# Rebalancing of the attention block's five engine streams: weight loads moved to the sync queue, and the feed-forward gating, normalisation, value and QK-split work moved to other slots of the 16-slot step

A Trainium2 kernel in raw Bass, reviewed for correctness before it was run.

## The reference

~~~python
import numpy as np
import jax
import jax.numpy as jnp
def _softmax(x, axis=-1):
    return jax.nn.softmax(x, axis=axis)
def _gelu(x):
    return jax.nn.gelu(x, approximate=True)
def _silu(x):
    return jax.nn.silu(x)
def _sigmoid(x):
    return jax.nn.sigmoid(x)
def _layernorm(x, axis=-1, eps=1e-05):
    m = jnp.mean(x, axis=axis, keepdims=True)
    v = jnp.var(x, axis=axis, keepdims=True)
    return (x - m) / jnp.sqrt(v + eps)
def _scatter_add(tgt, idx, src, axis=0):
    return tgt.at[idx].add(src)
def _segment_sum(src, seg, n):
    return jax.ops.segment_sum(src, seg, n)
kernel_name = 'mk_seq_preln_d1_jaxref_r4_775e1c'
def setup_inputs(seed: int=0):
    np.random.seed(seed)
    _w = jnp.asarray
    def _L0_attn_setup():
        import jax, jax.numpy as jnp
        import numpy as np
        MAX_W, MIN_W = (120, 24)
        key = jax.random.key(seed)
        ks = jax.random.split(key, 11)
        B, S, D, H = (2, 512, 256, 16)
        hd = D // H
        s = 1.0 / float(np.sqrt(D))
        return {'x': jax.random.normal(ks[0], (B, S, D), jnp.float32), 'alpha': jnp.float32(0.1), 'Wq': jax.random.normal(ks[1], (D, D), jnp.float32) * s, 'bq': jnp.zeros((D,), jnp.float32), 'Wk': jax.random.normal(ks[2], (D, D), jnp.float32) * s, 'bk': jnp.zeros((D,), jnp.float32), 'Wv': jax.random.normal(ks[3], (D, D), jnp.float32) * s, 'bv': jnp.zeros((D,), jnp.float32), 'W_o': jax.random.normal(ks[4], (H, hd, hd), jnp.float32), 'Wfc': jax.random.normal(ks[5], (D, D), jnp.float32) * s, 'bfc': jnp.zeros((D,), jnp.float32)}
    _L0_attn_in = _L0_attn_setup()
    def _L0_ffn_setup():
        import jax, jax.numpy as jnp
        import numpy as np
        DIM = 256
        HID = 512
        OUT = 256
        NE = 8
        TOPK = 2
        def _xavier(key, shape):
            fan_in, fan_out = (shape[-2], shape[-1])
            lim = jnp.sqrt(6.0 / (fan_in + fan_out))
            return jax.random.uniform(key, shape, jnp.float32, -lim, lim)
        key = jax.random.key(seed)
        ks = jax.random.split(key, 8)
        X = jax.random.normal(ks[0], (4, 256, DIM), jnp.float32)
        W1 = _xavier(ks[1], (NE, DIM, HID))
        W3 = _xavier(ks[2], (NE, DIM, HID))
        W2 = _xavier(ks[3], (NE, HID, OUT))
        b1 = jnp.zeros((NE, HID), jnp.float32)
        b3 = jnp.zeros((NE, HID), jnp.float32)
        b2 = jnp.zeros((NE, OUT), jnp.float32)
        Wg = _xavier(ks[4], (DIM, NE))
        bg = jnp.zeros((NE,), jnp.float32)
        Wf = _xavier(ks[5], (OUT, OUT))
        bf = jnp.zeros((OUT,), jnp.float32)
        return {'X': X, 'W1': W1, 'b1': b1, 'W3': W3, 'b3': b3, 'W2': W2, 'b2': b2, 'Wg': Wg, 'bg': bg, 'Wf': Wf, 'bf': bf}
    _L0_ffn_in = _L0_ffn_setup()
    _d = {'L0_attn_x': _L0_attn_in['x'], 'L0_attn_alpha': _L0_attn_in['alpha'], 'L0_attn_Wq': _L0_attn_in['Wq'], 'L0_attn_bq': _L0_attn_in['bq'], 'L0_attn_Wk': _L0_attn_in['Wk'], 'L0_attn_bk': _L0_attn_in['bk'], 'L0_attn_Wv': _L0_attn_in['Wv'], 'L0_attn_bv': _L0_attn_in['bv'], 'L0_attn_W_o': _L0_attn_in['W_o'], 'L0_attn_Wfc': _L0_attn_in['Wfc'], 'L0_attn_bfc': _L0_attn_in['bfc'], 'L0_ffn_W1': _L0_ffn_in['W1'], 'L0_ffn_b1': _L0_ffn_in['b1'], 'L0_ffn_W3': _L0_ffn_in['W3'], 'L0_ffn_b3': _L0_ffn_in['b3'], 'L0_ffn_W2': _L0_ffn_in['W2'], 'L0_ffn_b2': _L0_ffn_in['b2'], 'L0_ffn_Wg': _L0_ffn_in['Wg'], 'L0_ffn_bg': _L0_ffn_in['bg'], 'L0_ffn_Wf': _L0_ffn_in['Wf'], 'L0_ffn_bf': _L0_ffn_in['bf']}
    _x0 = _d['L0_attn_x']
    _d['L0_attn_x'] = jax.random.normal(jax.random.fold_in(jax.random.key(seed), 1), (16, 512, 256), dtype=_x0.dtype)
    del _x0
    return _d
def reference(L0_attn_x, L0_attn_alpha, L0_attn_Wq, L0_attn_bq, L0_attn_Wk, L0_attn_bk, L0_attn_Wv, L0_attn_bv, L0_attn_W_o, L0_attn_Wfc, L0_attn_bfc, L0_ffn_W1, L0_ffn_b1, L0_ffn_W3, L0_ffn_b3, L0_ffn_W2, L0_ffn_b2, L0_ffn_Wg, L0_ffn_bg, L0_ffn_Wf, L0_ffn_bf):
    def _L0_attn_ref(x, alpha, Wq, bq, Wk, bk, Wv, bv, W_o, Wfc, bfc):
        import jax, jax.numpy as jnp
        import numpy as np
        MAX_W, MIN_W = (120, 24)
        B, S, D = x.shape
        H, hd, _ = W_o.shape
        fluct = jnp.abs(x[:, -1] - x[:, -2])
        a = jax.nn.sigmoid(alpha)
        ewma_prev = fluct[0, 0]
        signal = a * fluct.mean() + (1.0 - a) * ewma_prev
        scale = jax.nn.sigmoid(signal)
        w = jnp.floor(MIN_W + (MAX_W - MIN_W) * scale).astype(jnp.int32)
        half = w // 2
        q = (x @ Wq + bq).reshape(B, S, H, hd).transpose(0, 2, 1, 3)
        k = (x @ Wk + bk).reshape(B, S, H, hd).transpose(0, 2, 1, 3)
        v = (x @ Wv + bv).reshape(B, S, H, hd).transpose(0, 2, 1, 3)
        inv_sqrt = 1.0 / float(np.sqrt(hd))
        scores = jnp.einsum('bhqd,bhkd->bhqk', q, k) * inv_sqrt
        idx = jnp.arange(S)
        band = jnp.abs(idx[:, None] - idx[None, :]) <= half
        scores = jnp.where(band[None, None], scores, -1e+30)
        attn = jax.nn.softmax(scores, axis=-1)
        out = jnp.einsum('bhqk,bhkd->bhqd', attn, v)
        out = jnp.einsum('bhqd,hdk->bhqk', out, W_o)
        out = out.transpose(0, 2, 1, 3).reshape(B, S, D)
        return out @ Wfc + bfc
    def _L0_ffn_ref(X, W1, b1, W3, b3, W2, b2, Wg, bg, Wf, bf):
        import jax, jax.numpy as jnp
        import numpy as np
        DIM = 256
        HID = 512
        OUT = 256
        NE = 8
        TOPK = 2
        def _xavier(key, shape):
            fan_in, fan_out = (shape[-2], shape[-1])
            lim = jnp.sqrt(6.0 / (fan_in + fan_out))
            return jax.random.uniform(key, shape, jnp.float32, -lim, lim)
        gating = jax.nn.softmax(X @ Wg + bg, axis=-1)
        top_k_indices = jnp.argsort(gating, axis=-1)[..., -TOPK:]
        h1 = jnp.einsum('bsd,edh->bseh', X, W1) + b1
        h3 = jnp.einsum('bsd,edh->bseh', X, W3) + b3
        h = jax.nn.silu(h1 * h3)
        expert_outputs = jnp.einsum('bseh,eho->bseo', h, W2) + b2
        topk_out = jnp.take_along_axis(expert_outputs, top_k_indices[..., None], axis=2)
        topk_w = jnp.take_along_axis(gating, top_k_indices, axis=-1)
        mixed = jnp.sum(topk_w[..., None] * topk_out, axis=2)
        return mixed @ Wf + bf
    x = L0_attn_x
    x = x + _L0_attn_ref(_layernorm(x, axis=-1), L0_attn_alpha, L0_attn_Wq, L0_attn_bq, L0_attn_Wk, L0_attn_bk, L0_attn_Wv, L0_attn_bv, L0_attn_W_o, L0_attn_Wfc, L0_attn_bfc)
    x = x + _L0_ffn_ref(_layernorm(x, axis=-1), L0_ffn_W1, L0_ffn_b1, L0_ffn_W3, L0_ffn_b3, L0_ffn_W2, L0_ffn_b2, L0_ffn_Wg, L0_ffn_bg, L0_ffn_Wf, L0_ffn_bf)
    return x
_drawn_inputs = setup_inputs
def setup_inputs(seed=0):
    import zlib
    import numpy as np
    out = dict(_drawn_inputs(seed))
    spreads = {'L0_attn_bq': (0.0, 0.1),
     'L0_attn_bk': (0.0, 0.8),
     'L0_attn_bv': (0.0, 0.1),
     'L0_attn_bfc': (0.0, 0.1),
     'L0_ffn_b1': (0.0, 0.339),
     'L0_ffn_b3': (0.0, 0.34),
     'L0_ffn_b2': (0.0, 0.1),
     'L0_ffn_bg': (0.0, 0.313),
     'L0_ffn_bf': (0.0, 0.1)}
    factors = {}
    for name, (base, spread) in spreads.items():
        noise = np.random.default_rng([zlib.crc32(name.encode()), seed]).standard_normal(out[name].shape)
        drawn = base * np.exp(spread * noise) if base else spread * noise
        out[name] = jnp.asarray(drawn.astype(out[name].dtype))
    for name, factor in factors.items():
        out[name] = (out[name] * factor).astype(out[name].dtype)
    return out
~~~

## The kernel before

This version passed the check below.

Parts that the change does not touch are left out, as marked.

~~~python
import numpy as np
import concourse.bass as bass
from concourse import mybir
from contextlib import ExitStack
F32 = mybir.dt.float32
F16 = mybir.dt.float16
BF16 = mybir.dt.bfloat16
I32 = mybir.dt.int32
U32 = mybir.dt.uint32
U16 = mybir.dt.uint16
ALU = mybir.AluOpType
ACT = mybir.ActivationFunctionType
AX = mybir.AxisListType
P = 128
B, S, D, H, HD = 16, 512, 256, 16, 16
MAX_W, MIN_W = 120, 24
HALF_MAX = MAX_W // 2
NT = S // P
NC = D // P
PAIRS = H // 2
QUADS = H // 4
WIN = P + 2 * HALF_MAX
EPS = 1e-5
NE, HID, TOPK = 8, 512, 2
FT = 512
NB = FT // P
KC = HID // P
TOKENS = B * S
REGION = TOKENS + FT
META = 8
M_TOKEN, M_GATES, M_FIRST = 0, 2, 6
ROW = 2 * D + META
NOWHERE = 1 << 20
NEG = -1e30
BOUND = 1.01 * float(np.sqrt(D * P))
W_TINY = 2.0 ** -30
X_SCALE = 2.0 ** 10
W_TOP = 2.0 ** 14
QK_TOP = 2.0 ** 11
M_SCALE = 2.0 ** 14
M_WQ, M_WK, M_WV, M_BQ, M_BK = range(5)
M_EB = 5
N_MAG = M_EB + 2 * NE
N_MATS, MAT = 3, NC * HID
# ... lines 45 to 91 left out
JOBS = shared_bank_jobs()
LOOP_FIRST, LOOP_TRIPS = 2, 4
JOBS_PER_TWO = JOBS[("D", LOOP_FIRST + 2, 0)] - JOBS[("D", LOOP_FIRST, 0)]
# ... lines 95 to 100 left out
def filled(eng, s_full, stage, b, k):
    if exists(b):
        bank, _, value = job(stage, b, k)
        eng.wait_ge(s_full[bank], value)
def taken(eng, s_free, stage, b, k):
    if exists(b):
        bank, _, value = job(stage, b, k)
        wait(eng, s_free[bank], value)
def pipeline(eng, lead, step):
    lead()
# ... lines 111 to 115 left out
    for i in range(LOOP_FIRST + 2 * LOOP_TRIPS, B):
        step(Batch(0, i))
def exists(b):
    return not isinstance(b.u, int) or 0 <= b.c < B
def is_expert(b):
    return not isinstance(b.u, int) or 0 <= b.c < NE
def build_setup(nc, io, keep):
    with ExitStack() as ctx:
        def sb(name, shape, dt=F32):
            return ctx.enter_context(nc.sbuf_tensor(name, shape, dt))
        def sem(name):
            return ctx.enter_context(nc.semaphore(name))
# ... lines 128 to 153 left out
        p_w2t = ctx.enter_context(nc.psum_tensor("p_w2t", [P, 2, NC, HID], F32))
        p_w2f = ctx.enter_context(nc.psum_tensor("p_w2f", [P, 2, KC, D], F32))
# ... lines 156 to 163 left out
        LOADS = 16 * 17
        @block.sync
        def _(sp):
# ... lines 167 to 198 left out
            for e in range(NE):
                if e + 2 < NE:
                    load_w2(e + 2)
                sp.wait_ge(s_wfc, e + 1)
                sp.dma_start(io["w2f"][e], w2f[e % 2][:].rearrange("p c d -> p (c d)")).then_inc(s_w2f[e % 2], 16)
            sp.wait_ge(s_ld, LOADS)
            sp.wait_ge(s_wo, 16 * H)
# ... lines 206 to 234 left out
        def _(act):
            act.wait_ge(s_exp, 1)
            nc.scalar.activation(sg[:, 1:2], sg[:, 0:1], ACT.Exp, scale=-1.0).then_inc(s_exped, 1)
            for e in range(NE):
                if e == 4:
                    act.wait_ge(s_exp, 2)
                    nc.scalar.activation(sg[:, 5:6], sg[:, 4:5], ACT.Exp, scale=-1.0).then_inc(s_exped, 1)
                act.wait_ge(s_wt, e + 1)
                nc.scalar.activation(w2_t[e % 2][:], p_w2t[:, e % 2], ACT.Copy).then_inc(s_wtc, 1)
                act.wait_ge(s_wf, e + 1)
                if e >= 2:
                    act.wait_ge(s_w2f[e % 2], 16 * (e // 2))
                nc.scalar.activation(w2f[e % 2][:], p_w2f[:, e % 2], ACT.Copy).then_inc(s_wfc, 1)
        @block.tensor
        def _(pe):
# ... lines 250 to 381 left out
def build_attention(nc, io, keep):
    with ExitStack() as ctx:
        def sb(name, shape, dt=F32):
            return ctx.enter_context(nc.sbuf_tensor(name, shape, dt))
        def pb(name, shape, dt=F32):
            return ctx.enter_context(nc.psum_tensor(name, shape, dt))
        def sem(name):
            return ctx.enter_context(nc.semaphore(name))
# ... lines 390 to 433 left out
        qk_dram = nc.dram_tensor("qk_dram", [2, 2, 2, D, S], F16, kind="Internal").ap()
# ... lines 435 to 451 left out
        STACK_DMAS = 14
        HALF = PAIRS // 2
# ... lines 454 to 456 left out
        def _(sp):
            def load_x(b):
                wait(sp, s_xn, (b + -2).count(1, 0))
                sp.dma_start(xt[b.par][:], io["x"][b.number()].rearrange("(t p) d -> p t d", p=P)).then_inc(s_x[b.par], 16)
            def load_residual(b):
                taken(sp, s_free, "D", b + -1, 1)
                sp.dma_start(x_res[:], io["x"][b.number()].rearrange("(t p) d -> p t d", p=P)).then_inc(s_xres, 16)
            def stage(b):
                sp.wait_ge(s_qk, b.count(4, 3))
                for part, src in enumerate((qk_hi, qk_lo)):
                    sp.dma_start(qk_dram[b.par, part].rearrange("w (m p) s -> p (w m) s", p=P), src[:]).then_inc(s_stage, 16)
            def stack(b, half):
                wait(sp, s_st, (b + -2).count(16, 8 * half + 7))
                done, pairs = s_stack[half][b.par], slice(HALF * half, HALF * half + HALF)
                for e in range(2):
                    p0 = 64 * e + 3 * HD
                    sp.dma_start(qs[b.par][p0:p0 + 1, pairs, :], io["const_rows"][0:1, pairs, :]).then_inc(done, 16)
                sp.wait_ge(s_stage, b.count(32, 31))
                for e in range(2):
                    for term, (qp, kp) in enumerate(((0, 0), (1, 0), (0, 1))):
                        p0 = 64 * e + HD * term
                        for w, part, dst in ((0, qp, qs[b.par][p0:p0 + HD, pairs, :]), (1, kp, ks[b.par][p0:p0 + HD, e, pairs, :])):
                            src = qk_dram[b.par, part, w].rearrange("(pr e d) s -> e d pr s", e=2, d=HD)[e][:, pairs, :]
                            sp.dma_start(dst, src).then_inc(done, 16)
            def store_weights(e):
                sp.wait_ge(s_wlo, e.count(3, 2))
                for part, src in enumerate((w_hi, w_lo)):
                    sp.dma_start(io["w_split"][e.number(), part], src[:].rearrange("p k c -> p (k c)")).then_inc(s_wst, 16)
                sp.dma_start(io["w_mags"][e.number()], w_all[:]).then_inc(s_wst, 16)
            def store_max(b):
                taken(sp, s_free, "M", b, 0)
                for e in range(2):
                    p0 = 64 * e + 3 * HD
                    sp.dma_start(qs[b.par][p0:p0 + 1, :, :], m_rows[PAIRS * e:PAIRS * (e + 1), :]).then_inc(s_mrow[b.par], 16)
            def store(b):
                sp.wait_ge(s_xo, b.count(1, 0))
                sp.dma_start(io["out"][b.number()].rearrange("(t p) d -> p t d", p=P), x2[:]).then_inc(s_x2st, 16)
            def lead():
                for p in range(2):
# ... lines 496 to 498 left out
                            pairs = slice(HALF * half, HALF * half + HALF)
                            sp.dma_start(ks[p][p0:p0 + 1, e, pairs, :], io["const_rows"][1:2, pairs, :]).then_inc(s_stack[half][p], 16)
                load_x(Batch(0, 0))
                load_x(Batch(0, 1))
                for b in range(2):
                    stage(Batch(0, b))
                    for half in range(2):
                        stack(Batch(0, b), half)
                    load_x(Batch(0, b + 2))
                store_max(Batch(0, 0))
                stage(Batch(0, 2))
            def step(i):
                load_residual(i)
                if exists(i + 4):
                    load_x(i + 4)
                if exists(i + 2):
                    stack(i + 2, 0)
                if exists(i + -1):
                    store(i + -1)
                if exists(i + 1):
                    store_max(i + 1)
                if exists(i + 3):
                    stage(i + 3)
                if exists(i + 2):
                    stack(i + 2, 1)
# ... lines 524 to 531 left out
        def _(pool):
# ... lines 533 to 537 left out
            def split_qk(b):
                for k in range(4):
                    taken(pool, s_free, "QK", b, k)
                    nc.gpsimd.tensor_tensor(qk_lo[:, k, :], qf[:, k, :], qk_hi[:, k, :], ALU.subtract).then_inc(s_qk, 1)
            def place(b):
                runs = keep["runs"]
# ... lines 544 to 572 left out
            def scatter(b, j):
                for t in range(NT):
                    nc.gpsimd.indirect_dma_start(out=io["routed"], out_offset=bass.IndirectOffsetOnAxis(
                        ap=slots[b.par][:, j, t:t + 1], axis=0), in_=rows[b.par][:, t, :].bitcast(U16), in_offset=None).then_inc(s_scat, 16)
            def all_magnitudes(e):
                pool.drain()
                wait_on_tick(nc, pool, keep["tick"], 0, s_wmag, e.count(3, 2))
# ... lines 580 to 582 left out
            def low_weights(e, k):
                pool.wait_ge(s_whi, e.count(3, k))
                nc.gpsimd.tensor_tensor(w_lo[:, k, :], w_mat[:, k, :], w_hi[:, k, :], ALU.subtract).then_inc(s_wlo, 1)
            def residual_out(b):
                pool.wait_ge(s_x2n, b.count(1, 0))
                nc.gpsimd.tensor_tensor(x2[:], x2[:], keep["bf_row"][:, None, :].to_broadcast([P, NT, D]), ALU.add).then_inc(s_xo, 1)
            def residual_bias(b):
                pool.wait_ge(s_xres, b.count(16, 15))
                nc.gpsimd.tensor_tensor(x_res[:], x_res[:], keep["bfc_row"][:, None, :].to_broadcast([P, NT, D]), ALU.add).then_inc(s_res, 1)
            def second_norm(b):
                pool.wait_ge(s_mv2, b.count(1, 0))
                rstd(var2, rs2).then_inc(s_rs2, 1)
            def low_rows(b):
                pool.wait_ge(s_hi2, b.count(1, 0))
                nc.gpsimd.tensor_tensor(rows[b.par][:, :, D:2 * D], x2n[:], rows[b.par][:, :, 0:D], ALU.subtract).then_inc(s_lo2, 1)
            def lead():
                for b in range(3):
                    norm(Batch(0, b))
                    split_qk(Batch(0, b))
            def step(i):
                before = exists(i + -1)
                expert = i + -2
                if before:
                    second_norm(i + -1)
                    low_rows(i + -1)
                if exists(i + -2):
                    place(i + -2)
                    scatter(i + -2, 0)
                if exists(i + 3):
                    norm(i + 3)
                if is_expert(expert):
                    all_magnitudes(expert)
                if exists(i + -2):
                    scatter(i + -2, 1)
                residual_bias(i)
                if before:
                    residual_out(i + -1)
                if is_expert(expert):
                    low_weights(expert, 0)
                    low_weights(expert, 1)
                if exists(i + 3):
                    split_qk(i + 3)
                if is_expert(expert):
                    low_weights(expert, 2)
                if isinstance(i.u, int) and i.c == B - 1:
                    second_norm(i)
                    for b in (i + -1, i):
                        if b.c == i.c:
                            low_rows(b)
                            residual_out(b)
                        place(b)
                        for j in range(TOPK):
                            scatter(b, j)
            pipeline(pool, lead, step)
            pool.wait_ge(s_scat, 16 * TOPK * NT * B)
        @block.scalar
        def _(act):
            def transposed_hi(b, c):
                if c == 0:
                    filled(act, s_full, "V", b + -2, 1)
                bank, _, full = job("T", b, c)
                act.wait_ge(s_full[bank], full)
                nc.scalar.activation(xh[b.par][:, c, :], p_sh[:, bank, :], ACT.Copy).then_inc(s_xh, 1)
            def scaled_qk(b):
                for k in range(4):
                    bank, _, full = job("QK", b, k)
                    act.wait_ge(s_full[bank], full)
                    if k == 0:
                        wait(act, s_qk, (b + -1).count(4, 3))
                    nc.scalar.activation(qf[:, k, :], p_sh[:, bank, :], ACT.Identity, bias=keep["qk_bias"][:, k:k + 1],
                                         scale=unscale[:, k // 2:k // 2 + 1]).then_inc(s_qf, 1)
            def exps(b, n):
                lo, hi, _ = window(n % NT)
                act.wait_ge(s_st, b.count(16, n))
                wait(act, s_pv, b.count(16, n - 2))
                nc.scalar.activation(probs[n % 2][:, :, 0:hi - lo].rearrange("p (a e) w -> p a e w", a=2),
                                     p_exp[:, :, 0:2 * WIN].rearrange("p a (e w) -> p a e w", e=2)[:, :, :, 0:hi - lo],
                                     ACT.Exp, scale=unscale[:, 3:4]).then_inc(s_pr, 1)
            def maxima(b):
                bank, _, full = job("M", b, 0)
                act.wait_ge(s_full[bank], full)
                wait(act, s_mrow[(b + -1).par], (b + -1).same_parity(32))
                nc.scalar.activation(m_rows[:], p_sh[0:H, bank, :], ACT.Copy, scale=-1.0 / M_SCALE).then_inc(s_free[bank], 1)
            def gate_operand(b, c):
                bank, _, full = job("G", b, c)
                act.wait_ge(s_full[bank], full)
                nc.scalar.activation(xt2[:, c, :], p_sh[:, bank, :], ACT.Copy).then_inc(s_free[bank], 1)
            def high_rows(b):
                act.wait_ge(s_x2n, b.count(1, 0))
                wait(act, s_scat, (b + -2).count(128, 127))
                nc.scalar.activation(rows[b.par][:, :, 0:D], x2n[:], ACT.Copy).then_inc(s_hi2, 1)
            def load_weights(e):
                wait(act, s_wlo, (e + -1).count(3, 2))
                for k, n in enumerate(("W1", "W3")):
                    act.dma_start(w_mat[:, k, :].rearrange("p (c h) -> p c h", c=NC),
                                  io[n][e.number()].rearrange("(c p) h -> p c h", p=P)).then_inc(s_wld, 16)
                act.dma_start(w_mat[:, 2, :], io["w2f"][e.number()]).then_inc(s_wld, 16)
            def squares(e, k):
                if k == 0:
                    act.wait_ge(s_wld, e.count(48, 47))
                    wait(act, s_wst, (e + -1).count(48, 47))
                nc.scalar.activation(w_hi[:, k, :], w_mat[:, k, :], ACT.Square, accum_out=w_mag[:, k:k + 1]).then_inc(s_wmag, 1)
            def scaled_weights(e, k):
                act.drain()
                if k == 0:
                    act.wait_ge(s_winv, e.count(1, 0))
                nc.scalar.activation(w_mat[:, k, :], w_mat[:, k, :], ACT.Copy, scale=w_inv[:, k:k + 1])
            def high_weights(e, k):
                act.drain()
                nc.scalar.activation(w_hi[:, k, :], w_mat[:, k, :], ACT.Copy).then_inc(s_whi, 1)
            def copy_ranks(b):
                bank, _, full = job("R", b, 0)
                act.wait_ge(s_full[bank], full)
                wait(act, s_placed, (b + -1).count(1, 0))
                nc.scalar.activation(ranks[:].rearrange("p a t e -> p (a t e)"), p_sh[:, bank, 0:2 * NT * NE], ACT.Copy).then_inc(s_free[bank], 1)
            def gate_exp(b):
                act.wait_ge(s_lg, b.count(1, 0))
                nc.scalar.activation(ge[:], lg[:], ACT.Exp).then_inc(s_ge, 1)
            def lead():
                for b in range(3):
                    for c in range(NC):
                        transposed_hi(Batch(0, b), c)
                    scaled_qk(Batch(0, b))
                    if b == 1:
                        maxima(Batch(0, 0))
            def step(i):
                for n in range(16):
                    exps(i, n)
                    if is_expert(i + -2):
                        if n == 0:
                            load_weights(i + -2)
                        if n in (5, 6, 7):
                            squares(i + -2, n - 5)
                        if n in (10, 12, 14):
                            scaled_weights(i + -2, n // 2 - 5)
                        if n in (11, 13, 15):
                            high_weights(i + -2, n // 2 - 5)
                    if exists(i + -1):
                        if n == 3:
                            high_rows(i + -1)
                        if n in (5, 6):
                            gate_operand(i + -1, n - 5)
                        if n == 9:
                            gate_exp(i + -1)
                    if exists(i + -2) and n == 4:
                        copy_ranks(i + -2)
                    if exists(i + 3) and n in (12, 13):
                        transposed_hi(i + 3, n - 12)
                if exists(i + 1):
                    maxima(i + 1)
                if exists(i + 3):
                    scaled_qk(i + 3)
                if isinstance(i.u, int) and i.c == B - 1:
                    copy_ranks(i + -1)
                    for c in range(NC):
                        gate_operand(i, c)
                    high_rows(i)
                    gate_exp(i)
                    copy_ranks(i)
            pipeline(act, lead, step)
        @block.vector
        def _(dve):
            def over_experts(x):
                return x[:, :, None].to_broadcast([P, NT, NE])
# ... lines 747 to 766 left out
            def transposed_lo(b, c):
                bank, _, _ = job("T", b, c)
                dve.wait_ge(s_xh, b.count(2, c))
                nc.vector.tensor_tensor(xl[b.par][:, c, :], p_sh[:, bank, :], xh[b.par][:, c, :],
                                        ALU.subtract).then_inc(s_free[bank], 1)
            def high_qk(b, k):
                if k == 0:
                    wait(dve, s_stage, (b + -1).count(32, 31))
                bank, _, _ = job("QK", b, k)
                dve.wait_ge(s_qf, b.count(4, k))
                nc.vector.tensor_scalar(qk_hi[:, k, :], p_sh[:, bank, :], unscale[:, k // 2:k // 2 + 1],
                                        keep["qk_bias"][:, k:k + 1], ALU.mult, ALU.add).then_inc(s_free[bank], 1)
            def weight_scales(e):
                dve.wait_ge(s_wall, e.count(1, 0))
# ... lines 781 to 786 left out
                nc.vector.tensor_scalar(w_inv[:], w_inv[:], W_TOP, None, ALU.mult).then_inc(s_winv, 1)
            def values(b, k):
                if k == 0:
                    wait(dve, s_pv, (b + -2).count(16, 15))
                bank, _, full = job("V", b, k)
                dve.wait_ge(s_full[bank], full)
                for t in range(2):
                    last = nc.vector.scalar_tensor_tensor(
# ... lines 795 to 797 left out
            def row_max(b, n):
# ... lines 799 to 803 left out
                nc.vector.tensor_reduce(
                    out=mx[:, t, 0:H].rearrange("p (e pr) -> p pr e", e=2)[:, 2 * hq:2 * hq + 2, :],
                    in_=p_max[:, :, 0:2 * WIN].rearrange("p a (e w) -> p a e w", e=2)[:, :, :, 0:hi - lo],
                    axis=AX.X, op=ALU.max).then_inc(s_mx, 1)
            def divide(b, hq):
                bank = hq % 2
                dve.drain()
# ... lines 811 to 823 left out
            def residual(b, k):
                if k == 0:
                    dve.wait_ge(s_res, b.count(1, 0))
                    wait(dve, s_x2st, (b + -1).count(16, 15))
                bank, _, full = job("D", b, k)
                dve.wait_ge(s_full[bank], full)
                nc.vector.tensor_tensor(x2[:, 2 * k:2 * k + 2, :], p_sh[:, bank, :].rearrange("p (t d) -> p t d", t=2),
                                        x_res[:, 2 * k:2 * k + 2, :], ALU.add).then_inc(s_free[bank], 1)
            def second_norm(b):
                dve.wait_ge(s_rs2, b.count(1, 0))
                filled(dve, s_full, "G", b + -1, 1)
                wait(dve, s_lo2, (b + -1).count(1, 0))
                normalise(x2n, x2, mv2, rs2).then_inc(s_x2n, 1)
            def logits(b):
                bank, _, full = job("G", b, 2)
                dve.wait_ge(s_full[bank], full)
                nc.vector.scalar_tensor_tensor(lg[:], p_sh[:, bank, 0:NT * NE].rearrange("p (t e) -> p t e", t=NT), 1.0 / X_SCALE,
                                               keep["bg_row"][:, None, :].to_broadcast([P, NT, NE]), ALU.mult, ALU.add).then_inc(s_free[bank], 1)
# ... lines 842 to 852 left out
            def choose(b, j):
                dve.drain()
                if j == 0:
                    wait(dve, s_placed, (b + -1).count(1, 0))
                nc.vector.tensor_reduce(out=gw[j][:], in_=gates[:], axis=AX.X, op=ALU.max)
                dve.drain()
# ... lines 859 to 877 left out
                            values(Batch(0, 0), k)
                        for n in range(16):
                            row_max(Batch(0, 0), n)
                    for c in range(NC):
                        transposed_lo(Batch(0, b), c)
                    for k in range(4):
                        high_qk(Batch(0, b), k)
            def step(i):
                before, after, ahead = exists(i + -1), exists(i + 1), exists(i + 3)
                for n in range(16):
                    if after:
                        row_max(i + 1, n)
                    if before:
                        if n == 0:
                            dve.drain()
                            part_stats(x2, st2)
                        if n == 1:
                            stats(st2, mv2, var2, s_mv2)
                        if n == 3:
                            second_norm(i + -1)
                        if n == 8:
                            logits(i + -1)
                        if n == 10:
                            softmax_gates(i + -1)
                    if exists(i + -2) and n == 2:
                        choose(i + -2, 1)
                    if is_expert(i + -2) and n == 10:
                        weight_scales(i + -2)
                    if after and n in (4, 5):
                        values(i + 1, n - 4)
                    if ahead:
                        if n == 7:
                            norm_part_stats(i + 3)
                        if n == 8:
                            stats(st1, mv1, var1, s_mv1)
                        if n == 9:
                            norm(i + 3)
                        if n in (14, 15):
                            transposed_lo(i + 3, n - 14)
                    if n in (6, 11, 13):
                        divide(i, (6, 11, 13).index(n))
                divide(i, QUADS - 1)
                for k in range(4):
                    if ahead:
                        high_qk(i + 3, k)
                    if k in (1, 2):
                        residual(i, k - 1)
                    if before and k == 1:
                        choose(i + -1, 0)
                if isinstance(i.u, int) and i.c == B - 1:
                    choose(i + -1, 1)
                    part_stats(x2, st2)
                    stats(st2, mv2, var2, s_mv2)
                    second_norm(i)
                    logits(i)
                    softmax_gates(i)
# ... lines 934 to 938 left out
        def _(pe):
            def shared(stage, b, k):
                bank, free, _ = job(stage, b, k)
                wait(pe, s_free[bank], free)
                return bank
            def transposes(stage, b, c, src, ready):
# ... lines 945 to 947 left out
                for t in range(NT):
                    last = nc.tensor.transpose(p_sh[:, bank, P * t:P * t + P], src[:, t, P * c:P * c + P], keep["ident"][:])
                last.then_inc(s_full[bank], 1)
            def project(b, k):
                n, m = "qk"[k // 2], k % 2
# ... lines 953 to 957 left out
                for j, (w, x) in enumerate(terms):
                    for c in range(NC):
                        last = nc.tensor.matmul(p_sh[:, bank, :], w[:, c, P * m:P * m + P], x[b.par][:, c, :],
                                                start=(j == 0 and c == 0), stop=(j == 2 and c == NC - 1))
                last.then_inc(s_full[bank], 1)
            def values(b, k):
                terms = [(xh, keep["wv_hi"]), (xh, keep["wv_lo"]), (xl, keep["wv_hi"])]
                bank = shared("V", b, k)
                for t in range(2 * k, 2 * k + 2):
                    for j, (x, w) in enumerate(terms):
                        for c in range(NC):
                            last = nc.tensor.matmul(p_sh[:, bank, D * (t % 2):D * (t % 2 + 1)], x[b.par][:, c, P * t:P * t + P],
                                                    w[:, c, :], start=(j == 0 and c == 0), stop=(j == 2 and c == NC - 1))
                last.then_inc(s_full[bank], 1)
            def masked_scores(ps, b, n, left, right):
                hq, t = n // NT, n % NT
# ... lines 974 to 982 left out
            def score_for_max(b, n):
                if n % 8 == 0:
                    pe.wait_ge(s_stack[n // 8][b.par], stacked(b))
                wait(pe, s_mx, b.count(16, n - 1))
                masked_scores(p_max, b, n, lambda e, pr: qs[b.par][:, pr, :], lambda e, pr: ks[b.par][:, e, pr, :]).then_inc(s_sc, 1)
            def score_for_exp(b, n):
                if n == 0:
                    pe.wait_ge(s_mrow[b.par], b.same_parity(32))
                wait(pe, s_pr, b.count(16, n - 1))
                masked_scores(p_exp, b, n, lambda e, pr: ks[b.par][:, e, pr, :], lambda e, pr: qs[b.par][:, pr, :]).then_inc(s_st, 1)
            def weigh_values(b, n):
# ... lines 994 to 998 left out
                if t == 0:
                    wait(pe, s_taken, b.count(4, hq - 2))
                pe.wait_ge(s_pr, b.count(16, n))
                for g in range(4):
# ... lines 1003 to 1006 left out
            def transpose_max(b):
                bank = shared("M", b, 0)
                pe.wait_ge(s_mx, b.count(16, 15))
                for t in range(NT):
                    last = nc.tensor.transpose(p_sh[:, bank, P * t:P * t + P], mx[:, t, :], keep["ident"][:])
                last.then_inc(s_full[bank], 1)
            def output(b, k):
                bank = shared("D", b, k)
                if k == 0:
                    pe.wait_ge(s_att, b.count(2, 1))
                for t in (2 * k, 2 * k + 1):
                    for a in range(NC):
                        last = nc.tensor.matmul(p_sh[:, bank, D * (t % 2):D * (t % 2 + 1)], att[:, a, P * t:P * t + P],
                                                keep["wc"][:, a, :], start=(a == 0), stop=(a == NC - 1))
                last.then_inc(s_full[bank], 1)
            def gate_logits(b):
                bank = shared("G", b, 2)
                for c in range(NC):
                    taken(pe, s_free, "G", b, c)
                for t in range(NT):
                    for c in range(NC):
                        last = nc.tensor.matmul(p_sh[:, bank, 8 * t:8 * t + 8], xt2[:, c, P * t:P * t + P], keep["wg"][:, c, :],
                                                start=(c == 0), stop=(c == NC - 1))
                last.then_inc(s_full[bank], 1)
            def rank(b):
                bank = shared("R", b, 0)
                pe.wait_ge(s_ch, b.count(1, 0))
                flat = chosen[:].rearrange("p t e -> p (t e)")
                nc.tensor.matmul(p_sh[:, bank, 0:NT * NE], keep["before_bf"][:], flat, start=True, stop=True)
                nc.tensor.matmul(p_sh[:, bank, NT * NE:2 * NT * NE], keep["ones_bf"][:], flat, start=True, stop=True).then_inc(s_full[bank], 1)
            def lead():
                for b in range(3):
# ... lines 1039 to 1041 left out
                        project(Batch(0, b), k)
                    if b == 1:
                        for k in range(2):
                            values(Batch(0, 0), k)
                        for n in range(16):
                            score_for_max(Batch(0, 0), n)
                        transpose_max(Batch(0, 0))
            def step(i):
                before, after, ahead = exists(i + -1), exists(i + 1), exists(i + 3)
                for n in range(16):
                    if exists(i + -2) and n == 4:
                        rank(i + -2)
                    if after and n in (4, 5):
                        values(i + 1, n - 4)
                    if before:
                        if n in (5, 6):
                            transposes("G", i + -1, n - 5, x2n, s_x2n)
                        if n == 8:
                            gate_logits(i + -1)
                    if ahead and n in (12, 13):
                        transposes("T", i + 3, n - 12, xn, s_xn)
                    if after:
                        score_for_max(i + 1, n)
                    score_for_exp(i, n)
                    if n:
                        weigh_values(i, n - 1)
                weigh_values(i, 15)
                if after:
                    transpose_max(i + 1)
                for k in range(4):
# ... lines 1072 to 1082 left out
def build_kept(nc, ctx):
    def sb(name, shape, dt=F32):
        return ctx.enter_context(nc.sbuf_tensor(name, shape, dt))
# ... lines 1086 to 1088 left out
def build_attention_kept(nc, ctx, keep):
    def sb(name, shape, dt=F32):
        return ctx.enter_context(nc.sbuf_tensor(name, shape, dt))
# ... lines 1092 to 1113 left out
T_COUNT, T_FIRST, T_FILL = range(3)
def build_tables(nc, io, kept):
    with ExitStack() as ctx:
        def sb(name, shape, dt=F32):
            return ctx.enter_context(nc.sbuf_tensor(name, shape, dt))
# ... lines 1119 to 1123 left out
        s_tab, s_mags = ctx.enter_context(nc.semaphore("s_tab")), ctx.enter_context(nc.semaphore("s_mags"))
# ... lines 1125 to 1166 left out
def build_experts(nc, io, kept):
    with ExitStack() as ctx:
        def sb(name, shape, dt=F32):
            return ctx.enter_context(nc.sbuf_tensor(name, shape, dt))
        def pb(name, shape, dt=F32):
            return ctx.enter_context(nc.psum_tensor(name, shape, dt))
        def sem(name):
            return ctx.enter_context(nc.semaphore(name))
# ... lines 1175 to 1196 left out
        MAX_TILES = TOKENS // FT
# ... lines 1198 to 1278 left out
        def _(act):
# ... lines 1280 to 1285 left out
            def body(e, j, g):
                for m in range(KC + 1):
                    if m < KC:
                        act.wait_ge(s_h, 4 * g + (m + 1))
                        act.wait_ge(s_p, 4 * g + max(m - 1, 0))
                        nc.scalar.activation(t1[m % 2][:], p_h[:, m % 2, 0, :], ACT.Identity, bias=kept["b13"][:, 0, e, m:m + 1],
                                             scale=kept["undo13"][:, 0, e:e + 1]).then_inc(s_t1, 1)
                    if m >= 1:
                        k = m - 1
# ... lines 1295 to 1297 left out
                        if k == 0:
                            act.wait_ge(s_y, g)
                        nc.scalar.activation(h[0][:, k, :], hf[k % 2][:], ACT.Copy, scale=kept["h_scale"][:, e:e + 1]).then_inc(s_hi, 1)
                copy_parts(g + 1)
                act.wait_ge(s_sc, 64 * g)
                for b in range(NB):
                    if b % 2 == 0:
                        act.wait_ge(s_yb, 2 * g + b // 2 + 1)
                    nc.scalar.activation(yw[:, b, :], y[:, b, :], ACT.Copy, scale=gate[:, b:b + 1]).then_inc(s_yw, 1)
            tiles(act, body)
        @block.vector
# ... lines 1309 to 1364 left out
def build_routing_kept(nc, ctx, keep):
    def sb(name, shape, dt=F32):
        return ctx.enter_context(nc.sbuf_tensor(name, shape, dt))
# ... lines 1368 to 1374 left out
def build_program(nc, io):
    io = dict(io)
    io["routed"] = nc.dram_tensor("routed", [NE * REGION, ROW], U16, kind="Internal").ap()
    io["w2f"] = nc.dram_tensor("w2f_scratch", [NE, P, MAT], F32, kind="Internal").ap()
    io["w_split"] = nc.dram_tensor("w_split", [NE, 2, P, N_MATS * MAT], F16, kind="Internal").ap()
    io["w_mags"] = nc.dram_tensor("w_mags", [NE, P, N_MATS], F32, kind="Internal").ap()
    io["const_rows"] = nc.dram_tensor("const_rows", [2, PAIRS, S], F16, kind="Internal").ap()
    with ExitStack() as ctx:
# ... lines 1383 to 1388 left out
        with ExitStack() as inner:
            kept["fill_rows"] = inner.enter_context(nc.sbuf_tensor("fill_rows", [P, NB, ROW], U16))
            build_tables(nc, io, kept)
            build_experts(nc, io, kept)
_INS = {"x": "L0_attn_x", "alpha": "L0_attn_alpha", "Wq": "L0_attn_Wq", "bq": "L0_attn_bq", "Wk": "L0_attn_Wk", "bk": "L0_attn_bk",
# ... lines 1394 to 1396 left out
def kernel(**inputs):
# ... lines 1398 to 1403 left out
    for name, given in _INS.items():
# ... lines 1405 to 1408 left out
        io[name] = nc.dram_tensor(f"in_{name}", a.shape, _mybir.dt.from_np(a.dtype), kind="ExternalInput").ap()
    io["out"] = nc.dram_tensor("out_0", [B, S, D], _mybir.dt.float32, kind="ExternalOutput").ap()
# ... lines 1411 to 1414 left out
~~~

## The change

The change evens out the software pipeline of the attention block. The expert weight loads leave the scalar queue for the sync queue. The second norm, gate transposes, logits, softmax and value projection each move one to four slots later, so that their producers have finished when they are reached. The last of the four `high_qk` evacuations moves to the start of the next step, to take work off the end of the step, and the third high-half weight copy goes between the `scaled_qk` copies. Pool computes the magnitudes before the norm, and does the low rows and residual output after it.

~~~diff
--- before.py
+++ after.py
@@ -477,8 +477,14 @@
                         p0 = 64 * e + HD * term
                         for w, part, dst in ((0, qp, qs[b.par][p0:p0 + HD, pairs, :]), (1, kp, ks[b.par][p0:p0 + HD, e, pairs, :])):
                             src = qk_dram[b.par, part, w].rearrange("(pr e d) s -> e d pr s", e=2, d=HD)[e][:, pairs, :]
                             sp.dma_start(dst, src).then_inc(done, 16)
+            def load_weights(e):
+                wait(sp, s_wlo, (e + -1).count(3, 2))
+                for k, n in enumerate(("W1", "W3")):
+                    sp.dma_start(w_mat[:, k, :].rearrange("p (c h) -> p c h", c=NC),
+                                 io[n][e.number()].rearrange("(c p) h -> p c h", p=P)).then_inc(s_wld, 16)
+                sp.dma_start(w_mat[:, 2, :], io["w2f"][e.number()]).then_inc(s_wld, 16)
             def store_weights(e):
                 sp.wait_ge(s_wlo, e.count(3, 2))
                 for part, src in enumerate((w_hi, w_lo)):
                     sp.dma_start(io["w_split"][e.number(), part], src[:].rearrange("p k c -> p (k c)")).then_inc(s_wst, 16)
@@ -507,8 +513,10 @@
                     load_x(Batch(0, b + 2))
                 store_max(Batch(0, 0))
                 stage(Batch(0, 2))
             def step(i):
+                if is_expert(i + -2):
+                    load_weights(i + -2)
                 load_residual(i)
                 if exists(i + 4):
                     load_x(i + 4)
                 if exists(i + 2):
@@ -603,21 +611,21 @@
                 before = exists(i + -1)
                 expert = i + -2
                 if before:
                     second_norm(i + -1)
-                    low_rows(i + -1)
                 if exists(i + -2):
                     place(i + -2)
                     scatter(i + -2, 0)
+                if is_expert(expert):
+                    all_magnitudes(expert)
                 if exists(i + 3):
                     norm(i + 3)
-                if is_expert(expert):
-                    all_magnitudes(expert)
+                if before:
+                    low_rows(i + -1)
+                    residual_out(i + -1)
                 if exists(i + -2):
                     scatter(i + -2, 1)
                 residual_bias(i)
-                if before:
-                    residual_out(i + -1)
                 if is_expert(expert):
                     low_weights(expert, 0)
                     low_weights(expert, 1)
                 if exists(i + 3):
@@ -642,16 +650,15 @@
                     filled(act, s_full, "V", b + -2, 1)
                 bank, _, full = job("T", b, c)
                 act.wait_ge(s_full[bank], full)
                 nc.scalar.activation(xh[b.par][:, c, :], p_sh[:, bank, :], ACT.Copy).then_inc(s_xh, 1)
-            def scaled_qk(b):
-                for k in range(4):
-                    bank, _, full = job("QK", b, k)
-                    act.wait_ge(s_full[bank], full)
-                    if k == 0:
-                        wait(act, s_qk, (b + -1).count(4, 3))
-                    nc.scalar.activation(qf[:, k, :], p_sh[:, bank, :], ACT.Identity, bias=keep["qk_bias"][:, k:k + 1],
-                                         scale=unscale[:, k // 2:k // 2 + 1]).then_inc(s_qf, 1)
+            def scaled_qk(b, k):
+                bank, _, full = job("QK", b, k)
+                act.wait_ge(s_full[bank], full)
+                if k == 0:
+                    wait(act, s_qk, (b + -1).count(4, 3))
+                nc.scalar.activation(qf[:, k, :], p_sh[:, bank, :], ACT.Identity, bias=keep["qk_bias"][:, k:k + 1],
+                                     scale=unscale[:, k // 2:k // 2 + 1]).then_inc(s_qf, 1)
             def exps(b, n):
                 lo, hi, _ = window(n % NT)
                 act.wait_ge(s_st, b.count(16, n))
                 wait(act, s_pv, b.count(16, n - 2))
@@ -670,14 +677,8 @@
             def high_rows(b):
                 act.wait_ge(s_x2n, b.count(1, 0))
                 wait(act, s_scat, (b + -2).count(128, 127))
                 nc.scalar.activation(rows[b.par][:, :, 0:D], x2n[:], ACT.Copy).then_inc(s_hi2, 1)
-            def load_weights(e):
-                wait(act, s_wlo, (e + -1).count(3, 2))
-                for k, n in enumerate(("W1", "W3")):
-                    act.dma_start(w_mat[:, k, :].rearrange("p (c h) -> p c h", c=NC),
-                                  io[n][e.number()].rearrange("(c p) h -> p c h", p=P)).then_inc(s_wld, 16)
-                act.dma_start(w_mat[:, 2, :], io["w2f"][e.number()]).then_inc(s_wld, 16)
             def squares(e, k):
                 if k == 0:
                     act.wait_ge(s_wld, e.count(48, 47))
                     wait(act, s_wst, (e + -1).count(48, 47))
@@ -701,38 +702,40 @@
             def lead():
                 for b in range(3):
                     for c in range(NC):
                         transposed_hi(Batch(0, b), c)
-                    scaled_qk(Batch(0, b))
+                    for k in range(4):
+                        scaled_qk(Batch(0, b), k)
                     if b == 1:
                         maxima(Batch(0, 0))
             def step(i):
                 for n in range(16):
                     exps(i, n)
                     if is_expert(i + -2):
-                        if n == 0:
-                            load_weights(i + -2)
                         if n in (5, 6, 7):
                             squares(i + -2, n - 5)
-                        if n in (10, 12, 14):
-                            scaled_weights(i + -2, n // 2 - 5)
                         if n in (11, 13, 15):
-                            high_weights(i + -2, n // 2 - 5)
+                            scaled_weights(i + -2, (n - 11) // 2)
+                        if n in (12, 14):
+                            high_weights(i + -2, (n - 12) // 2)
                     if exists(i + -1):
-                        if n == 3:
+                        if n in (7, 8):
+                            gate_operand(i + -1, n - 7)
+                        if n == 9:
                             high_rows(i + -1)
-                        if n in (5, 6):
-                            gate_operand(i + -1, n - 5)
-                        if n == 9:
+                        if n == 13:
                             gate_exp(i + -1)
                     if exists(i + -2) and n == 4:
                         copy_ranks(i + -2)
                     if exists(i + 3) and n in (12, 13):
                         transposed_hi(i + 3, n - 12)
                 if exists(i + 1):
                     maxima(i + 1)
-                if exists(i + 3):
-                    scaled_qk(i + 3)
+                for k in range(4):
+                    if exists(i + 3):
+                        scaled_qk(i + 3, k)
+                    if is_expert(i + -2) and k == 1:
+                        high_weights(i + -2, 2)
                 if isinstance(i.u, int) and i.c == B - 1:
                     copy_ranks(i + -1)
                     for c in range(NC):
                         gate_operand(i, c)
@@ -886,40 +889,41 @@
                 before, after, ahead = exists(i + -1), exists(i + 1), exists(i + 3)
                 for n in range(16):
                     if after:
                         row_max(i + 1, n)
+                    if before and exists(i + 2) and n == 0:
+                        high_qk(i + 2, 3)
                     if before:
-                        if n == 0:
-                            dve.drain()
+                        if n == 1:
                             part_stats(x2, st2)
-                        if n == 1:
+                        if n == 3:
                             stats(st2, mv2, var2, s_mv2)
-                        if n == 3:
+                        if n == 4:
                             second_norm(i + -1)
-                        if n == 8:
+                        if n == 12:
                             logits(i + -1)
-                        if n == 10:
+                        if n == 14:
                             softmax_gates(i + -1)
                     if exists(i + -2) and n == 2:
                         choose(i + -2, 1)
                     if is_expert(i + -2) and n == 10:
                         weight_scales(i + -2)
-                    if after and n in (4, 5):
-                        values(i + 1, n - 4)
+                    if after and n in (5, 6):
+                        values(i + 1, n - 5)
                     if ahead:
-                        if n == 7:
+                        if n == 8:
                             norm_part_stats(i + 3)
-                        if n == 8:
+                        if n == 9:
                             stats(st1, mv1, var1, s_mv1)
-                        if n == 9:
+                        if n == 10:
                             norm(i + 3)
                         if n in (14, 15):
                             transposed_lo(i + 3, n - 14)
-                    if n in (6, 11, 13):
-                        divide(i, (6, 11, 13).index(n))
+                    if n in (7, 11, 13):
+                        divide(i, (7, 11, 13).index(n))
                 divide(i, QUADS - 1)
                 for k in range(4):
-                    if ahead:
+                    if ahead and k < 3:
                         high_qk(i + 3, k)
                     if k in (1, 2):
                         residual(i, k - 1)
                     if before and k == 1:
@@ -1050,14 +1054,14 @@
                 before, after, ahead = exists(i + -1), exists(i + 1), exists(i + 3)
                 for n in range(16):
                     if exists(i + -2) and n == 4:
                         rank(i + -2)
-                    if after and n in (4, 5):
-                        values(i + 1, n - 4)
+                    if after and n in (5, 6):
+                        values(i + 1, n - 5)
                     if before:
-                        if n in (5, 6):
-                            transposes("G", i + -1, n - 5, x2n, s_x2n)
-                        if n == 8:
+                        if n in (7, 8):
+                            transposes("G", i + -1, n - 7, x2n, s_x2n)
+                        if n == 10:
                             gate_logits(i + -1)
                     if ahead and n in (12, 13):
                         transposes("T", i + 3, n - 12, xn, s_xn)
                     if after:
~~~

## The check

The check is the build for the chip, then a run in the instruction-level simulator with its race detector on. The run must end, and the outputs must be finite and agree with the reference within bounds. The ways it can end:

A. it passes
B. a data race: two accesses to the same memory (SBUF, PSUM or DRAM) that nothing orders, a PSUM bank conflict among them
C. a semaphore race: a wait that different increments can meet, or an increment or clear that is not ordered with a wait and can change what the wait sees
D. deadlock or hang: instructions wait on each other for ever, whether the build finds the cycle, the simulator stops, or the run times out
E. NaN or inf turns up in an output or on the way
F. wrong values: finite, but they differ from the reference by more than the check allows
G. a read of memory that was never written or still holds another tile's data, or an access out of bounds
H. the build refuses the kernel: no space, an operand or instruction that the hardware rules do not allow, or a check of the builder such as low-precision accumulation
I. the chip stops the program with an error

## The review, before the run

**Shared PSUM banks.** The PE order per step was R, V0, V1, G0, G1, G2, T0, T1, M, then QK and D. The new slots (4; 5, 6; 7, 8; 10; 12, 13) keep that order, so the untouched `JOBS` numbering still holds. G2 at n=10 waits for `gate_operand` at ACT n=7 and n=8. T1 at n=13 can need the bank freed by `logits` at DVE n=12, which depends only on PE n=12. No cycle there.

**Deferred `high_qk(…, 3)`.** The lead covers batches 0 to 2. Steps 0 to 12 do k=0..2 of batches 3 to 15, and steps 1 to 13 do k=3 at n=0. Each runs exactly once. SP `stage(i+3)` and Pool `split_qk(i+3)` in step i now need DVE step i+1, n=0. That slot's `row_max(i+2, 0)` needs only `stack(i+2, 0)`, which SP issues before `stage`. The second half is needed from n=8. No deadlock.

**`load_weights` on SP.** `wait(sp, s_wlo, (e + -1).count(3, 2))` covers Pool's reads of `w_mat`. Through `s_whi` and the ACT drains it also covers ACT's use of `w_mat`. `s_wld` still receives 48 per expert, now from the sync queue. Safe.

**Weights on ACT.** `scaled_weights` runs at 11, 13, 15. `high_weights` runs at 12, 14 and after `scaled_qk` k=1. Each starts with `act.drain()`. Pool takes `low_weights(expert, 2)` after `split_qk`, and ACT waits on neither in between. Safe.

**Pool order.** `all_magnitudes` needs `squares` at ACT n=7, and `norm` needs DVE `stats` at n=9. DVE then takes `weight_scales` before `norm` at n=10, the same order. `low_rows` needs `high_rows` at ACT n=9. `residual_out` still waits for `s_x2n`. Safe.

**x2 on the Vector engine: the place to trust least.** `residual(i, 1)` writes `x2[:, 2:4, :]` at the end of step i. `part_stats(x2, st2)` reads all of x2 in step i+1. The old code had `dve.drain()` directly before that read at n=0. The new code reads at n=1 with no drain.

The Trainium skill's VectorE page says program order does not make a same-engine read-after-write safe. This kernel drains before such reads elsewhere, in `choose`, `divide` and `high_weights`.

In most steps another chain replaces the drain:
- `row_max(i+1, 0)` follows the residual and increments `s_mx`.
- PE's `score_for_max(i+1, 1)` waits for that through `wait(pe, s_mx, b.count(16, n - 1))`, then increments `s_sc`.
- `row_max(i+1, 1)` should wait on `s_sc`, and `part_stats` comes after it.

With in-order completion, the residual write is therefore finished.

That chain exists only under `if after:`. At i=15, `after` is `exists(16)`, which is false, so neither `row_max` is issued. `high_qk(i + 2, 3)` is skipped because batch 17 does not exist. `choose(13, 1)`, which drains, comes only at n=2. In step 14 the drain of `choose(13, 0)` falls at k=1, before `residual(14, 1)` at k=2, and k=3 issues nothing.

DVE therefore runs `residual(14, 1)` and then `part_stats(x2, st2)` back to back, with no drain or semaphore wait between them. The residual's own `s_free` increment does not come back to DVE before n=1. `load_residual(15)` waits for it, but that reaches DVE only through `s_res` at the end of step 15.

The body of `part_stats` is not shown. The old explicit drain in front of it suggests it has none of its own. The tail call for batch 15 is covered by the drain inside `choose(i + -1, 1)`.

**Other use of x2.** `second_norm` at n=4 is ordered through `s_mv2` and `s_rs2`. The store is ordered through `s_xo` and `s_x2st`. `stats` at n=3 is followed by Pool's rstd. Arithmetic, shapes and dtypes are unchanged.

The likely first failure is an unordered write and read of x2 on the Vector engine in the last step.

Chances: A 0.20, B 0.68, C 0.02, D 0.05, E 0.01, F 0.01, G 0.01, H 0.01, I 0.01.

Forecast: B.

## The result

The version failed with a data race.

~~~text
RaceCondition: Single-core race (core 0)
READ(x2_sb) without proper synchronization with prior op WRITE(x2_sb) which is DVE instruction #1388, but this READ is only synchronized with DVE instructions through #1386.
Prior Instruction I-4553 : DVE TensorTensor wait:S[s_full0]>=115 out=[dt.float32@x2_sb_set+512:[[1024, 128], [1, 512]]] in=[dt.float32@p_sh_set:[[1024, 128], [1, 512]], dt.float32@x_res_set+512:[[1024, 128], [1, 512]]] op=AluOpType.add  update:S[s_free0]++1
Current Instruction I-4556 : DVE BNStats out=[dt.float32@st2_set+12:[[24, 128], [1, 6]]] in=[dt.float32@x2_sb_set+512:[[1024, 128], [1, 256]]] 
~~~

## The repair

A later version passed the same check. Against the failing version:

~~~diff
--- before.py
+++ after.py
@@ -888,18 +888,19 @@
             def step(i):
                 before, after, ahead = exists(i + -1), exists(i + 1), exists(i + 3)
                 for n in range(16):
                     if after:
                         row_max(i + 1, n)
                     if before and exists(i + 2) and n == 0:
                         high_qk(i + 2, 3)
                     if before:
                         if n == 1:
+                            dve.drain()
                             part_stats(x2, st2)
                         if n == 3:
                             stats(st2, mv2, var2, s_mv2)
                         if n == 4:
                             second_norm(i + -1)
                         if n == 12:
                             logits(i + -1)
                         if n == 14:
                             softmax_gates(i + -1)
~~~

## Why

The fault is a lost drain in front of `part_stats(x2, st2)` in the Vector engine's step. The old code at n=0 ran `dve.drain()` and then `part_stats(x2, st2)`. The change moved the call to `if n == 1:` and left the drain out.

The message identifies both sides. The prior write goes to `x2_sb_set+512`, 512 elements per partition. That is `x2[:, 2 * k:2 * k + 2, :]` with k=1, so it is a `residual(b, 1)`, and its update is the `s_free` increment of that function. The read is a BNStats of 256 elements at `x2_sb_set+512`, writing `st2_set+12`. With 6 values per tile, this is the third of the four 256-wide tiles, t=2, inside `part_stats`.

The two instructions are I-4553 and I-4556. If the numbers run consecutively in the Vector stream, only I-4554 and I-4555 lie between them, and these fit the BNStats of t=0 and t=1. So nothing stands between the residual and `part_stats`.

Only one step has that shape. Counting through the code:

- In step 14, `ahead` is false because batch 17 does not exist. At k=1 the engine does `residual(14, 0)` and then `choose(13, 0)`, which drains.
- At k=2 it does `residual(14, 1)`. At k=3 it does nothing.
- In step 15, `after` is `exists(16)`, which is false, so neither `row_max` is issued. `high_qk(i + 2, 3)` is skipped as well.
- At n=1 `part_stats` reads x2. The next drain, in `choose(13, 1)`, comes at n=2.

This also explains why t=2 is named and not t=0. Tiles 0 and 1 were written by `residual(14, 0)`, before the drains of `choose(13, 0)`. Tiles 2 and 3 were written after the last of those drains. The message says the read is synchronised "through #1386" while the write is #1388, which agrees.

In steps 1 to 14 `row_max(i + 1, 0)` and `row_max(i + 1, 1)` stand in between. The second depends on PE's `score_for_max`, which waits on `s_mx`, and that count comes from the first. This chain can stand in for the drain. The lines of `row_max` that would hold its wait are left out, so that step is inferred. It agrees with the tool naming a read that fits only step 15.

The repair adds one line, `dve.drain()`, directly before `part_stats(x2, st2)` at n=1. The drain holds the read until the earlier Vector work has finished, `residual(i - 1, 1)` included, whether or not `row_max` was issued. This cures the missing order; it does not merely hide it from the detector. It is the only line in the printed repair, so the other moves of the change pass the check as they stand.

The evidence does not settle how the tool counts its "#" numbers, what #1387 is, or the value 115, since the job table is left out. Whether a drain issued only in the last step would be enough is not run.

## On a chip

The Trainium skill's VectorE page says program order does not make a same-engine read-after-write safe and reports stale reads measured on trn2, so the missing order is a real one. The same page reports that one intervening Vector instruction removed the stale read in those measurements, and here two BNStats appear to lie between the write and the flagged read, so wrong data is possible in principle but not likely. Nothing shown measures this case on a chip.

## The review in hindsight

The forecast was right, and it named the write, the read and the step that the message points to. The deciding step was to ask what replaced the drain and then to test that replacement at the edge: "That chain exists only under `if after:`. At i=15, `after` is `exists(16)`, which is false". Checking that the drain of `choose(13, 0)` falls before `residual(14, 1)` closed the remaining way out.

One point was left coarse. The review treats the read as all of x2. Tiles 0 and 1 are covered by the drains in `choose(13, 0)`, because `residual(14, 0)` precedes them at k=1. Only tiles 2 and 3 are exposed, and the tool named tile 2. The printed order of `residual(i, k - 1)` and `choose(i + -1, 0)` shows this before any run.

## What to carry to other kernels

When work is moved to another slot of a software pipeline, a drain or wait in front of it must move with it, or each producer must be shown to be ordered by something else. If other instructions now provide that order, check the first and last steps, where guards such as `if after:` can switch them off. A read on the Vector engine of what that engine wrote still needs a drain or a semaphore wait between the two: issue order alone is not enough for the race detector, and the Trainium skill's VectorE page says it is not safe on trn2 either.
